# A change to a kernel

A Trainium2 kernel in raw Bass. Each change is traced through the code before it is run; then its result is given, and at the end why.

## The inputs

From the reference program:

~~~python
kernel_name = 'mk_seq_preln_d4_jaxref_r8_9c3d10'
~~~

The reference program's inputs, by name, type and shape:

~~~text
L0_attn_x: float32 [8, 256, 256]
L0_attn_wq: float32 [256, 256]
L0_attn_wk: float32 [256, 256]
L0_attn_wv: float32 [256, 256]
L0_attn_wo: float32 [256, 256]
L0_attn_bo: float32 [256]
L0_ffn_w_gate: float32 [256, 64]
L0_ffn_w_shared_up: float32 [256, 128]
L0_ffn_w_shared_down: float32 [64, 256]
L0_ffn_w_up: float32 [64, 256, 64]
L0_ffn_w_down: float32 [64, 32, 256]
L1_attn_wq: float32 [256, 256]
L1_attn_wk: float32 [256, 256]
L1_attn_wv: float32 [256, 256]
L1_attn_wo: float32 [256, 256]
L1_attn_rel_pos: float32 [127, 8]
L1_ffn_in_gamma: float32 [256]
L1_ffn_in_beta: float32 [256]
L1_ffn_agg_w: float32 [256, 256]
L1_ffn_agg_b: float32 [256]
L1_ffn_pn_gamma: float32 [256]
L1_ffn_pn_beta: float32 [256]
L1_ffn_d1_w: float32 [256, 1024]
L1_ffn_d1_b: float32 [1024]
L1_ffn_d2_w: float32 [1024, 256]
L1_ffn_d2_b: float32 [256]
L1_ffn_bc_w: float32 [256, 256]
L1_ffn_bc_b: float32 [256]
L1_ffn_gate_w: float32 [256, 256]
L1_ffn_gate_b: float32 [256]
L1_ffn_out_gamma: float32 [256]
L1_ffn_out_beta: float32 [256]
L2_attn_wq: float32 [256, 2048]
L2_attn_bq: float32 [2048]
L2_attn_wkv: float32 [256, 1024]
L2_attn_bkv: float32 [1024]
L2_attn_wo: float32 [2048, 256]
L2_ffn_Wsh_up: float32 [2, 256, 128]
L2_ffn_Wsh_down: float32 [2, 128, 256]
L2_ffn_Wrt_up: float32 [16, 256, 128]
L2_ffn_Wrt_down: float32 [16, 128, 256]
L2_ffn_W_router: float32 [256, 16]
L3_attn_Wq: float32 [3072, 256]
L3_attn_Wk: float32 [3072, 256]
L3_attn_Wv: float32 [2048, 256]
L3_attn_Wo: float32 [256, 2048]
L3_ffn_gate_w: float32 [256, 32]
L3_ffn_w_gate: float32 [32, 256, 176]
L3_ffn_w_up: float32 [32, 256, 176]
L3_ffn_w_down: float32 [32, 176, 256]
L3_ffn_sw_gate: float32 [256, 352]
L3_ffn_sw_up: float32 [256, 352]
L3_ffn_sw_down: float32 [352, 256]
~~~

## The kernel

This version passes the check below. Parts that the changes do not touch are left out, as marked.

~~~python
import math
from contextlib import ExitStack
import numpy as np
import concourse.bass as bass
from concourse import mybir
F32 = mybir.dt.float32
F32R = mybir.dt.float32r
BF16 = mybir.dt.bfloat16
I32 = mybir.dt.int32
ALU = mybir.AluOpType
ACT = mybir.ActivationFunctionType
AX = mybir.AxisListType
P = 128
B, S, C = 8, 256, 256
TILES = B * S // P
KT = C // P
QT = S // P
# ... lines 18 to 23 stand in the diff
        return
    eng.wait_ge(sem, value)
class Stage:
    def __init__(self, core):
        self.nc, self.core, self.stack, self.sems = core.nc, core, ExitStack(), []
# ... lines 29 to 36 left out
    def sb(self, name, shape, dtype=F32):
        return self.stack.enter_context(self.nc.sbuf_tensor(self.core.unique(name), shape, dtype))
    def sem(self, name):
        s = self.nc.alloc_semaphore(self.core.unique(name))
        self.sems.append(s)
        return s
class Core:
    def __init__(self, nc, stack):
        self.nc, self.count = nc, 0
        def sb(name, shape, dtype=F32):
            return stack.enter_context(nc.sbuf_tensor(name, shape, dtype))
        self.x = sb("x_sb", [P, TILES, C])
        self.rstd = sb("rstd", [P, TILES])
# ... lines 50 to 55 stand in the diff
                                             for name in ("norm_t_high", "norm_t_low"))
        self.bank = [stack.enter_context(nc.psum_tensor(f"bank{i}", [P, 512], F32)) for i in range(8)]
# ... lines 58 to 60 left out
def load_stage(core, x_in, ident_in):
    nc = core.nc
    with Stage(core) as st:
        loaded, zeroed = st.sem("loaded"), st.sem("zeroed")
        with nc.Block() as block:
            @block.gpsimd
# ... lines 67 to 73 stand in the diff
                sp.dma_start(core.ident[:], ident_in).then_inc(loaded, 16)
# ... lines 75 to 88 left out
def norm_stage(core, early_loads=(), depth=4, eps=1e-5, whole=None, normed=None):
    nc, x = core.nc, core.x
    DEPTH, PART, BY_DVE = depth, 2 * QT, B // 2
    with Stage(core) as st:
# ... lines 93 to 101 left out
        bank = core.bank
        def columns(t, b):
            return t[:, :, b * S:(b + 1) * S]
        with nc.Block() as block:
# ... lines 106 to 110 left out
            def _(pool):
                nc.gpsimd.memset(minus_half[:], -0.5).then_inc(pool_step, 1)
                for n in range(TILES // PART):
                    part = slice(n * PART, (n + 1) * PART)
                    pool.wait_ge(meanvar_ready, (n + 1) * PART)
# ... lines 116 to 203 left out
        self.HG, self.G, self.rope, self.causal, self.scale = heads, groups, rope, causal, scale
# ... lines 205 to 208 left out
        at, self.segment, self.parts = 0, {}, []
        for name, width, s in zip(names, widths, scales):
# ... lines 211 to 213 left out
        self.wo_at, self.width = at, at + heads * C
# ... lines 215 to 224 left out
        self.sums = [i for i, p in enumerate(self.pieces) if p[1]]
def wide_attention_stage(core, cfg, w_in, consts_in):
    nc, x, bank = core.nc, core.x, core.bank
# ... lines 228 to 231 left out
    p_bank, s_bank, t_bank, o_bank, y_bank = bank[0:2], bank[2:4], bank[4], bank[5], bank[6:8]
# ... lines 233 to 247 left out
            zeroed = st.sem("zeroed")
# ... lines 249 to 253 left out
            bias = st.sb("bias", [P, G, HG + 1])
# ... lines 255 to 265 left out
        sums = [st.sb("sums", [P, QT]) for _ in range(2)]
        inv = [st.sb("inv", [P, QT]) for _ in range(2)]
# ... lines 268 to 698 left out
        self.scale = -1 / math.sqrt(self.D)
# ... lines 700 to 708 left out
def narrow_attention_stage(core, cfg, w_in, wo_in, rows_in, table_in, bias_in=None, blanks=None):
    nc, x, bank = core.nc, core.x, core.bank
# ... lines 711 to 713 left out
    W = KT * C
# ... lines 715 to 728 left out
        sums = [st.sb("sums", [P, QT, H]) for _ in range(2)]
        probs = [[st.sb("probs", [P, QT, S]) for _ in range(4)] for _ in range(2)]
        probs_t = [[st.sb("probs_t", [P, NB]) for _ in range(4)] for _ in range(2)]
        inv = st.sb("inv", [P, QT, H])
# ... lines 733 to 741 left out
        zeroed, bias_added = st.sem("zeroed"), st.sem("bias_added")
# ... lines 743 to 1033 left out
    def __init__(self, experts, top, groups, gated, act, router, capacity=None):
        self.E, self.top, self.NG, self.gated, self.act = experts, top, groups, gated, act
        self.router, self.capacity = router, capacity
# ... lines 1037 to 1040 left out
        self.width = self.pick_at + P
def route_stage(core, cfg, w_in, gates_t, consts_in, early_loads):
    nc, bank, E = core.nc, core.bank, cfg.E
    FILL = 8 - cfg.top
    CHUNK = 512
# ... lines 1046 to 1051 left out
        logits_t = [st.sb("logits_t", [E, CHUNK]) for _ in range(2)]
        logits = st.sb("logits", [P, TILES, E])
        scored = st.sb("scored", [P, TILES, E])
# ... lines 1055 to 1058 left out
        total, inv, tile_max = (st.sb(n, [P, TILES]) for n in ("total", "inv", "tile_max"))
        gates = st.sb("gates", [P, TILES, P])
        w_loaded, w_high, w_low = st.sem("w_loaded"), st.sem("w_high"), st.sem("w_low")
        t_done, t_copied = st.sem("t_done"), st.sem("t_copied")
        logits_done, logits_ready = st.sem("logits_done"), st.sem("logits_ready")
        scored_ready, chain, gates_ready = st.sem("scored_ready"), st.sem("chain"), st.sem("gates_ready")
        g_done, g_high, g_low = st.sem("g_done"), st.sem("g_high"), st.sem("g_low")
        shifted_ready = st.sem("shifted_ready")
        if cfg.capacity:
            before = st.sb("before", [P, P])
# ... lines 1069 to 1137 left out
                def after(ins):
                    steps[0] += 1
                    ins.then_inc(chain, 1)
                    dve.wait_ge(chain, steps[0])
                def spread(t, n):
                    return t.rearrange("p (t a) -> p t a", a=1).to_broadcast([P, TILES, n])
# ... lines 1144 to 1219 left out
def experts_stage(core, cfg, w_in, gates_t, staged, w_loaded):
    nc, x, bank, NG = core.nc, core.x, core.bank, cfg.NG
    HALF, STEP = TILES * P // 2, 512
    a_bank, up_bank, pick_bank, y_bank = bank[0:2], bank[2], bank[3], bank[4:8]
    with Stage(core) as st:
# ... lines 1225 to 1260 left out
        with nc.Block() as block:
# ... lines 1262 to 1325 left out
            def _(act):
# ... lines 1327 to 1331 left out
                def work(g):
                    for s in range(2):
# ... lines 1334 to 1339 left out
                        nc.scalar.activation(hidden_parts[s][0][:], hidden[s][:], ACT.Copy).then_inc(hidden_high, 1)
# ... lines 1341 to 1344 left out
            def _(dve):
# ... lines 1346 to 1352 left out
                def add_to_x(c):
                    dve.wait_ge(y_done, c + 1)
                    for i, y in enumerate(y_bank):
                        tile = c * TILES // 2 + 2 * i
                        tiles = x[:, tile:tile + 2, :]
                        ins = nc.vector.tensor_tensor(tiles, y[:].rearrange("p (t c) -> p t c", t=2), tiles, ALU.add)
                    ins.then_inc(y_read, 1)
                def work(g):
                    for s in range(2):
# ... lines 1362 to 1366 left out
                        if cfg.gated:
                            dve.wait_ge(up_done, r + 1)
                            nc.vector.tensor_tensor(hidden[s][:], acted[s][:], up_bank[:], ALU.mult).then_inc(gated_ready, 1)
# ... lines 1370 to 1372 left out
                        nc.vector.tensor_tensor(hidden[s][:], source[:], pick_bank[:], ALU.mult).then_inc(hidden_ready, 1)
# ... lines 1374 to 1383 left out
class SparseExperts:
    def __init__(self, experts, top, hidden, gated, act, router, tiles, shared, sums, crowded):
# ... lines 1386 to 1410 stand in the diff
    def take(self, rows, shape, dtype=F32):
        n = math.prod(shape)
        floats = n if dtype != BF16 else -(-n // 2)
        part = self.tensor[0:rows, self.at:self.at + floats]
        self.at += floats
        if dtype != F32:
            part = part.bitcast(dtype)[:, 0:n]
# ... lines 1418 to 1438 stand in the diff
            self.tile = self.e >= 0
# ... lines 1440 to 1447 left out
    def steps_of(enter, up, turn, leave):
        for first, end in ((0, SHARED), (SHARED, N)):
            for n in range(first, end + 3):
# ... lines 1451 to 1458 stand in the diff
        weights = st.sb("weights", [P, E * W])
        shared = st.sb("shared", [P, max(shared_width, OUT_RING * C)])
        tile_rows = [norm_t[:, i * ROW:(i + 1) * ROW] for i in range(RING)]
        product = [shared[:, i * C:(i + 1) * C] for i in range(OUT_RING)]
        if cfg.crowded:
            rows_at = E * W - TILES * ROW
# ... lines 1465 to 1477 stand in the diff
        chosen = early.take(P, [TILES, E])
        best, slot_best = early.take(P, [TILES, 8]), early.take(P, [TILES, 8])
        total, inv, tile_max = (early.take(P, [TILES]) for _ in range(3))
        earlier = early.take(P, [P])
        earlier_bf, ones_bf = early.take(P, [P], BF16), early.take(P, [P], BF16)
# ... lines 1483 to 1501 stand in the diff
        gate = st.sb("gate", [P, RING])
        x_t = [st.sb("x_t", [P, KT, P]) for _ in range(2)]
        acted = [st.sb("acted", [P, LH]) for _ in range(2)]
# ... lines 1505 to 1511 stand in the diff
        row_normed, rows_ready = st.sem("row_normed"), st.sem("rows_ready")
        dispatched = [st.sem("dispatched") for _ in range(PORTIONS)]
        row_loaded = [st.sem("row_loaded") for _ in range(RING)]
        x_t_done, x_t_copied, gate_ready = st.sem("x_t_done"), st.sem("x_t_copied"), st.sem("gate_ready")
# ... lines 1516 to 1524 stand in the diff
        first_weights = (weights[:, 0:early_weights], weights_in[:, 0:early_weights]) if cfg.crowded else (weights[:], weights_in)
        norm_stage(core, [(router_w[:], router_in, router_loaded)] + [(t[:], source, tables_loaded) for t, source in zip(tables, tables_in)]
                   + [(shared[:, 0:shared_width], shared_in, shared_loaded), (*first_weights, weights_loaded)], whole=norm_kt, normed=normed)
        with nc.Block() as block:
            @block.sync
            def _(sp):
                if cfg.crowded:
                    sp.wait_ge(rows_ready, 1)
# ... lines 1533 to 1562 stand in the diff
                nc.tensor.matmul(count_bank[0:E, 0:P], before_bf[1][:, TILES, :], ones_bf, start=True, stop=True).then_inc(counts_done, 1)
                pe.wait_ge(tiles_ready, 1)
# ... lines 1565 to 1577 stand in the diff
                    for kt in range(KT):
                        ins = nc.tensor.transpose(x_bank[i.e % 2][:, kt * P:(kt + 1) * P], tile_rows[i.e % RING][:, kt * P:(kt + 1) * P],
                                                  core.ident[:])
# ... lines 1581 to 1613 left out
                pe.wait_ge(zeroed, 1)
# ... lines 1615 to 1625 stand in the diff
                    nc.scalar.activation(acted[i.n % 2][:, 0:i.hidden], up_bank[i.n % 2][:, 0:i.hidden], cfg.act)\
                        .then_inc(acted_ready if cfg.gated else hidden_ready, 1)
                def scaled(i):
# ... lines 1629 to 1639 stand in the diff
            def _(dve):
                count = [0]
                def after(ins):
                    count[0] += 1
                    ins.then_inc(chain, 1)
                    dve.wait_ge(chain, count[0])
                def spread(t, n):
                    return t.rearrange("p (t a) -> p t a", a=1).to_broadcast([P, TILES, n])
# ... lines 1648 to 1659 left out
                ins.then_inc(zeroed, 1)
                nc.vector.memset(ones_bf, 1.0)
# ... lines 1662 to 1668 stand in the diff
                    after(nc.vector.memset(group_values[:, :, GROUPS_OF:8], -BIG))
                dve.wait_ge(tables_loaded, 16 * len(tables))
# ... lines 1671 to 1682 stand in the diff
                    choose(group_values, group_replaced, group_chosen, GROUPS_OF, 2)
                    after(nc.vector.tensor_scalar(group_chosen, group_chosen, -MASKED, MASKED, ALU.mult, ALU.add))
# ... lines 1685 to 1702 left out
                dve.wait_ge(scored_ready, 1)
# ... lines 1704 to 1706 left out
                else:
                    after(nc.vector.tensor_tensor(scored, chosen, scored, ALU.mult))
# ... lines 1709 to 1737 stand in the diff
                    nc.vector.scalar_tensor_tensor(picked[:], row[:, SLOTS_AT:SLOTS_AT + E], own_slot[:, i.e:i.e + 1],
                                                   row[:, GATES_AT:GATES_AT + E], ALU.is_equal, ALU.mult,
                                                   accum_out=gate[:, i.e % RING:i.e % RING + 1]).then_inc(gate_ready, 1)
                def gated(i):
                    dve.wait_ge(acted_ready, i.n + 1)
                    need(dve, h_done, i.n - 1)
                    nc.vector.tensor_tensor(hidden[i.n % 2][:, 0:i.hidden], acted[i.n % 2][:, 0:i.hidden],
                                            up_bank[i.n % 2][:, i.hidden:2 * i.hidden], ALU.mult).then_inc(hidden_ready, 1)
# ... lines 1746 to 1750 left out
                def add_shared(i):
# ... lines 1752 to 1781 stand in the diff
    AGG, BC, D1, D2 = 0, KT * C, 2 * KT * C, 2 * KT * C + KT * hidden
    with Stage(core) as st:
# ... lines 1784 to 1786 left out
        rows = st.sb("rows", [B, 6, C])
        columns = st.sb("columns", [P, HB + 2 * KT])
        wide_rows = st.sb("wide_rows", [P, 2, C])
        gate = st.sb("gate", [P, KT, TILES * P])
        last, current, thought, thought_bias = (st.sb(n, [B, C]) for n in ("last", "current", "thought", "thought_bias"))
# ... lines 1792 to 1800 left out
        var_eps, rstd, shift = (st.sb(n, [P, TILES]) for n in ("var_eps", "rstd", "shift"))
        loaded, last_loaded = st.sem("loaded"), st.sem("last_loaded")
        gate_high, gate_low, gate_done, gate_ready = st.sem("gate_high"), st.sem("gate_low"), st.sem("gate_done"), st.sem("gate_ready")
# ... lines 1804 to 1814 left out
        def tiles(t, b):
            return t[:, b * QT:(b + 1) * QT]
        with nc.Block() as block:
# ... lines 1818 to 1940 left out
            def _(dve):
                count = [0]
                def after(ins):
                    count[0] += 1
                    ins.then_inc(chain, 1)
                    dve.wait_ge(chain, count[0])
# ... lines 1947 to 1970 left out
                for n in range(steps):
# ... lines 1972 to 1975 left out
                    nc.vector.tensor_tensor(act_in[:], wide_bank[:, 0:HB * B].rearrange("p (h b) -> p h b", h=HB),
                                            columns[:, 0:HB].rearrange("p (h a) -> p h a", a=1).to_broadcast([P, HB, B]),
                                            ALU.add).then_inc(act_in_ready, 1)
# ... lines 1979 to 1982 left out
                dve.wait_ge(product_done, 2 + 2 * steps)
                nc.vector.tensor_tensor(message_t[:], wide_bank[:, 0:KT * B].rearrange("p (k b) -> p k b", k=KT),
                                        columns[:, HB + KT:HB + 2 * KT].rearrange("p (k a) -> p k a", a=1).to_broadcast([P, KT, B]),
                                        ALU.add).then_inc(message_ready, 1)
# ... lines 1987 to 1999 left out
                def make_shift(b):
                    dve.wait_ge(rstd_ready, b + 1)
                    nc.vector.scalar_tensor_tensor(tiles(shift, b), tiles(meanvar, b)[:, :, 0], -1.0, tiles(rstd, b),
                                                   ALU.mult, ALU.mult).then_inc(shift_ready, 1)
                def finish(b):
# ... lines 2005 to 2009 left out
                    nc.vector.tensor_tensor(tiles(x, b), tiles(x, b), tiles(z, b), ALU.add).then_inc(x_written, 1)
# ... lines 2011 to 2017 left out
def four_layers_kernel(nc, d, out):
    narrow = (NarrowAttention(16, causal=True), NarrowAttention(32, causal=False))
# ... lines 2020 to 2034 stand in the diff
            with Stage(core) as held:
# ... lines 2036 to 2062 left out
    return np.concatenate([np.zeros((P, P), np.float32), later, np.zeros((P, P), np.float32)], axis=1)
# ... lines 2064 to 2071 left out
def rotation_table():
    inv = 1.0 / np.float32(10000.0) ** (np.arange(0, 64, 2, dtype=np.float32) / np.float32(64))
# ... lines 2074 to 2076 left out
    scale = np.float32(1 / 8)
# ... lines 2078 to 2095 left out
        blocks.append(np.concatenate(parts, axis=1))
    return np.stack(blocks)
def hidden_groups(ups, down, owner):
    rows = down.shape[0]
# ... lines 2100 to 2104 left out
    for at in range(0, whole, P):
# ... lines 2106 to 2119 left out
def expert_columns(ups, down):
    rows = down.shape[0]
    down = np.concatenate([down, np.zeros((-rows % P, C), down.dtype)])
    return np.concatenate([by_contraction(np.concatenate(ups, axis=1)), by_contraction(down)], axis=1)
def sparse_weights(i):
# ... lines 2125 to 2127 left out
    parts = [slice(at, at + 176) for at in (0, 176)]
    return {"experts_2": np.concatenate([expert_columns([up[e]], down[e]) for e in range(16)], axis=1),
# ... lines 2130 to 2142 stand in the diff
    def by_tile(w):
        return w.reshape(KT, P, -1).transpose(1, 0, 2)
    n = np.arange(P)
    bias_2, value_bias_2 = wide_biases_2(i)
    return {
# ... lines 2148 to 2154 left out
        "place_1": head_rows(32)[0], "spread_1": head_rows(32)[1],
# ... lines 2156 to 2164 stand in the diff
        "thought_columns": np.concatenate([thought(w).reshape(-1, P) for w in ("d1_b", "gate_b", "bc_b")]).T,
# ... lines 2166 to 2177 left out
~~~

## The check

Each version is built for the chip and then run in the instruction-level simulator with its race detector on. The run must end, and the outputs must be finite and agree with the reference within bounds. A version can fail by a data race, a semaphore race, a deadlock, NaN or inf, wrong values, a read of memory that it has not written, or a refusal by the build. The simulator fills memory that was never written with NaN and refuses most reads of bytes that still belong to an earlier tile.

## Change 1, to the kernel above

~~~diff
--- before.py
+++ after.py
@@ -18,6 +18,7 @@
 BIG = 3.0e38
 MASKED = -1.0e30
 BLANK = 336
+BLANK_TILES = 47
 PAIRS = B // 2
 def need(eng, sem, value):
     if isinstance(value, int) and value <= 0:
@@ -50,6 +51,7 @@
         self.shift = sb("shift", [P, TILES])
         self.ident = sb("ident_sb", [P, P])
         self.blank = sb("blank", [P, BLANK])
+        self.blank_ids = sb("blank_ids", [P, BLANK_TILES], I32)
         self.ident_bf = sb("ident_bf", [P, P], BF16)
         self.split = ExitStack()
         self.norm_t_high, self.norm_t_low = (self.split.enter_context(nc.sbuf_tensor(name, [P, KT, TILES * P], F32R))
@@ -67,7 +69,8 @@
             def _(pool):
                 nc.gpsimd.memset(core.blank[:], 0.0).then_inc(zeroed, 1)
                 pool.wait_ge(zeroed, 1)
-                nc.gpsimd.iota(core.blank[:, C:C + 1].bitcast(I32), [[0, 1]], base=TILES * P, channel_multiplier=1)
+                nc.gpsimd.iota(core.blank[:, BLANK - 1:BLANK].bitcast(I32), [[0, 1]], base=TILES * P, channel_multiplier=1)
+                nc.gpsimd.iota(core.blank_ids[:], [[P, BLANK_TILES]], base=2 * TILES * P, channel_multiplier=1)
             @block.sync
             def _(sp):
                 sp.dma_start(core.x[:], x_in).then_inc(loaded, 16)
@@ -1386,25 +1389,37 @@
         self.E, self.top, self.H, self.gated, self.act = experts, top, hidden, gated, act
         self.router, self.tiles, self.shared, self.sums, self.crowded = router, tiles, shared, sums, crowded
         self.width = self.part_width(hidden)
-        self.row = -(-(C + 1 + 2 * experts) // 16) * 16
+        self.copies = 1 if sums else top
+        self.used = C + 1 + 2 * experts if sums else C + 2
+        self.row = -(-(self.used + (1 if sums else 0)) // 16) * 16
+        self.id_at = self.row - 1 if sums else C
+        assert not sums or self.row == BLANK
     def part_width(self, hidden):
         return KT * hidden * (2 if self.gated else 1) + -(-hidden // P) * C
-SUM_ROWS = TILES * P + P
 class Scratch:
     def __init__(self, core, name, cfg):
         self.cfg = cfg
         self.rows = core.nc.dram_tensor(f"rows_{name}", (cfg.tiles * P, cfg.row), F32).ap()
-        self.sums = [core.nc.dram_tensor(f"sums_{name}_{r}", (SUM_ROWS, C), F32).ap() for r in range(cfg.sums)]
+        if cfg.sums:
+            self.results = [core.nc.dram_tensor(f"sums_{name}_{r}", (TILES * P + P, C), F32).ap() for r in range(cfg.sums)]
+        else:
+            self.results = [core.nc.dram_tensor(f"products_{name}", ((cfg.top * TILES + cfg.tiles) * P, C), F32).ap()]
+            assert cfg.top == 2 and cfg.tiles == BLANK_TILES
         self.blank = core.nc.alloc_semaphore(f"blank_{name}")
-        self.WRITES = 1 + cfg.sums
+        self.blank_rows = core.nc.alloc_semaphore(f"blank_rows_{name}")
+        self.WRITES = cfg.sums or 1
 def write_blanks(core, sp, scratch):
     cfg = scratch.cfg
     sp.dma_start(scratch.rows.rearrange("(i p) r -> p i r", p=P),
                  core.blank[:, 0:cfg.row].rearrange("p (a r) -> p a r", a=1).to_broadcast([P, cfg.tiles, cfg.row]))\
-        .then_inc(scratch.blank, 16)
-    for s in scratch.sums:
-        sp.dma_start(s.rearrange("(i p) c -> p i c", p=P),
-                     core.blank[:, 0:C].rearrange("p (a c) -> p a c", a=1).to_broadcast([P, SUM_ROWS // P, C])).then_inc(scratch.blank, 16)
+        .then_inc(scratch.blank_rows, 16)
+    if cfg.sums:
+        for s in scratch.results:
+            sp.dma_start(s.rearrange("(i p) c -> p i c", p=P),
+                         core.blank[:, 0:C].rearrange("p (a c) -> p a c", a=1).to_broadcast([P, TILES + 1, C])).then_inc(scratch.blank, 16)
+    else:
+        sp.wait_ge(scratch.blank_rows, 16)
+        sp.dma_start(scratch.rows[:, cfg.id_at].rearrange("(i p) -> p i", p=P).bitcast(I32), core.blank_ids[:]).then_inc(scratch.blank, 16)
 class Arena:
     def __init__(self, tensor, at):
         self.tensor, self.at = tensor, at
@@ -1418,21 +1433,26 @@
         if len(shape) == 2:
             part = part.rearrange("p (a b) -> p a b", a=shape[0])
         return part
+QUARTERS = 4
+QUARTER = P // QUARTERS
 def sparse_stage(core, cfg, router_in, weights_in, shared_in, tables_in, scratch):
     nc, x, bank, E, H, TOP = core.nc, core.x, core.bank, cfg.E, cfg.H, cfg.top
-    NT, ROW, W, SUMS = cfg.tiles, cfg.row, cfg.width, cfg.sums
+    NT, ROW, W, SUMS, COPIES = cfg.tiles, cfg.row, cfg.width, cfg.sums, cfg.copies
+    MOST = TILES
     FILL = 8 - TOP
     GROUPS_OF = 4 if cfg.router == "limited" else 0
-    SLOTS_AT, GATES_AT = C + 1, C + 1 + E
+    SLOTS_AT, GATES_AT, ID_AT, GATE_AT = C + 1, C + 1 + E, cfg.id_at, C + 1
     RING, OUT_RING = 12, 8
+    LANES = SUMS or OUT_RING
     PORTIONS = 4
-    PT = TILES // PORTIONS
     x_bank, up_bank, h_bank, y_bank = bank[0:2], bank[2:4], bank[4:6], bank[6:8]
-    logits, count_bank, place_bank = bank[0][:, 0:TILES * E].rearrange("p (t e) -> p t e", t=TILES), bank[0], bank[1][:, 0:TILES * E]
+    logits_bank, back_bank, place_bank, count_bank, number_bank = bank[0], bank[1], bank[2][:, 0:TILES * E], bank[3], bank[0]
     LH = max(H, max(cfg.shared))
     KL = -(-LH // P)
     shared_at = [sum(cfg.part_width(h) for h in cfg.shared[:i]) for i in range(len(cfg.shared))]
     shared_width = sum(cfg.part_width(h) for h in cfg.shared)
+    sends = [(t, k) for k in range(TOP) for t in range(TILES)] if COPIES > 1 else [(t, k) for t in range(TILES) for k in range(TOP)]
+    PART = len(sends) // PORTIONS
     class Item:
         def __init__(self, n):
             self.n, self.e = n, n - len(cfg.shared) * TILES
@@ -1451,8 +1471,8 @@
                 for work, at in ((enter, n), (up, n - 1), (turn, n - 2), (leave, n - 3)):
                     if work and first <= at < end:
                         work(Item(at))
-    def added_before(e):
-        return 16 * (e // SUMS)
+    def landed(e):
+        return 16 * (e // LANES + 1)
     with Stage(core) as st:
         norm_t = st.sb("norm_t", [P, KT * TILES * P])
         norm_kt = norm_t[:].rearrange("p (k t) -> p k t", k=KT)
@@ -1465,13 +1485,15 @@
             early_weights = (rows_at // W - cfg.crowded) * W
             early, late = Arena(weights, early_weights), Arena(weights, rows_at)
         else:
-            early, late = Arena(st.sb("routing", [P, 6 * 1024]), 0), Arena(st.sb("token_rows", [P, TILES * ROW]), 0)
-        in_weights = min(SUMS, E * W // (TILES * C))
-        sums = [weights[:, i * TILES * C:(i + 1) * TILES * C].rearrange("p (t c) -> p t c", t=TILES) for i in range(in_weights)]
-        sums += [st.sb("sums", [P, TILES, C])[:] for _ in range(in_weights, SUMS)]
+            early, late = Arena(st.sb("routing", [P, 7 * 1024]), 0), Arena(st.sb("token_rows", [P, COPIES * TILES * ROW]), 0)
+        RESULTS = SUMS or TOP
+        assert RESULTS * TILES * C <= E * W
+        results = [weights[:, i * TILES * C:(i + 1) * TILES * C].rearrange("p (t c) -> p t c", t=TILES) for i in range(RESULTS)]
         room = Arena(late.tensor, late.at)
         normed = [room.take(P, [QT, C]) for _ in range(4)]
-        rows = late.take(P, [TILES, ROW])
+        rows = [late.take(P, [TILES, ROW]) for _ in range(COPIES)]
+        logits_t = early.take(P, [4 * P])
+        logits = early.take(P, [TILES, E])
         scored = early.take(P, [TILES, E])
         padded = early.take(P, [TILES, E + FILL])
         replaced = early.take(P, [TILES, E + FILL])
@@ -1483,19 +1505,23 @@
         chosen_bf = early.take(P, [TILES, E], BF16)
         before_bf = [early.take(P, [TILES + 1, E], BF16) for _ in range(2)]
         below_bf = early.take(E, [TILES + 1, E], BF16)
-        steps, below = early.take(E, [TILES]), early.take(E, [2, E])
-        over, tiles_of = early.take(E, [TILES]), early.take(E, [1])
+        steps, below = early.take(E, [MOST]), early.take(E, [2, E])
+        over, tiles_of = early.take(E, [MOST]), early.take(E, [1])
         tiles_bf = early.take(E, [P], BF16)
         past, past_bf, numbers = early.take(E, [1]), early.take(E, [NT], BF16), early.take(E, [NT])
         if GROUPS_OF:
             group_values = early.take(P, [TILES, 8 + 6])
             group_replaced = early.take(P, [TILES, 8 + 6])
             group_chosen = early.take(P, [TILES, GROUPS_OF])
+        if SUMS:
+            slots, gates = rows[0][:, :, SLOTS_AT:SLOTS_AT + E], rows[0][:, :, GATES_AT:GATES_AT + E]
+        else:
+            slots, gates, own = (early.take(P, [TILES, E]) for _ in range(3))
         if cfg.crowded:
             assert early.at <= rows_at and late.at <= E * W
-        router_w = st.sb("router_w", [P, KT, E])
+        router_w = st.sb("router_w", [P, KT, QUARTER])
         own_slot = st.sb("own_slot", [P, NT])
-        token = st.sb("token", [P, TILES], I32)
+        token = st.sb("token", [P, COPIES * TILES], I32)
         expert_at = st.sb("expert_at", [1, NT], I32)
         slot = st.sb("slot", [P, TILES, 8], I32)
         picked = st.sb("picked", [P, E])
@@ -1505,7 +1531,7 @@
         hidden = [st.sb("hidden", [P, KL * P]) for _ in range(2)] if cfg.gated else acted
         hidden_t = [st.sb("hidden_t", [P, KL, P]) for _ in range(2)]
         router_loaded, tables_loaded, weights_loaded = st.sem("router_loaded"), st.sem("tables_loaded"), st.sem("weights_loaded")
-        logits_done, padded_ready = st.sem("logits_done"), st.sem("padded_ready")
+        logits_done, logits_copied, back_done, logits_ready = (st.sem(n) for n in ("logits_done", "logits_copied", "back_done", "logits_ready"))
         shifted_ready, scored_ready, chain, chosen_ready = st.sem("shifted_ready"), st.sem("scored_ready"), st.sem("chain"), st.sem("chosen_ready")
         counts_done, tiles_ready, places_done = st.sem("counts_done"), st.sem("tiles_ready"), st.sem("places_done")
         past_ready, numbers_done, expert_ready = st.sem("past_ready"), st.sem("numbers_done"), st.sem("expert_ready")
@@ -1516,9 +1542,9 @@
         up_done, acted_ready, hidden_ready = st.sem("up_done"), st.sem("acted_ready"), st.sem("hidden_ready")
         h_done, h_copied, y_done = st.sem("h_done"), st.sem("h_copied"), st.sem("y_done")
         shared_added, product_ready = st.sem("shared_added"), st.sem("product_ready")
-        added = [st.sem("added") for _ in range(SUMS)]
-        sums_loaded = [st.sem("sums_loaded") for _ in range(SUMS)]
-        zeroed, sum_added = st.sem("zeroed"), st.sem("sum_added")
+        added = [st.sem("added") for _ in range(LANES)]
+        results_loaded = [st.sem("results_loaded") for _ in range(RESULTS)]
+        zeroed, result_added = st.sem("zeroed"), st.sem("result_added")
         shared_loaded = st.sem("shared_loaded")
         WEIGHT_LOADS = 1 + (1 + PORTIONS if cfg.crowded else 0)
         tables = (earlier, steps, below, numbers, own_slot, token)
@@ -1533,30 +1559,40 @@
                     sp.wait_ge(expert_ready, 1)
                     sp.dma_start(weights[:, early_weights:rows_at], weights_in[:, early_weights:rows_at]).then_inc(weights_loaded, 16)
                 for i in range(PORTIONS):
-                    sp.wait_ge(dispatched[i], 16 * TOP * PT)
+                    sp.wait_ge(dispatched[i], 16 * PART)
                     if cfg.crowded:
-                        at = slice(rows_at + i * PT * ROW, rows_at + (i + 1) * PT * ROW)
+                        at = slice(rows_at + i * TILES // PORTIONS * ROW, rows_at + (i + 1) * TILES // PORTIONS * ROW)
                         sp.dma_start(weights[:, at], weights_in[:, at]).then_inc(weights_loaded, 16)
                 sp.wait_ge(up_done, SHARED)
                 for e in range(NT):
                     if e >= RING:
-                        sp.wait_ge(added[(e - RING) % SUMS], added_before(e - RING) + 16)
+                        sp.wait_ge(added[(e - RING) % LANES], landed(e - RING))
                     sp.dma_start(tile_rows[e % RING], scratch.rows[e * P:(e + 1) * P, :]).then_inc(row_loaded[e % RING], 16)
                 sp.wait_ge(y_done, N)
-                for e in range(NT - SUMS, NT):
-                    r = e % SUMS
-                    sp.wait_ge(added[r], added_before(e) + 16)
-                    sp.dma_start(sums[r], scratch.sums[r][0:TILES * P, :].rearrange("(p t) c -> p t c", p=P)).then_inc(sums_loaded[r], 16)
+                if SUMS:
+                    for e in range(NT - SUMS, NT):
+                        r = e % SUMS
+                        sp.wait_ge(added[r], landed(e))
+                        sp.dma_start(results[r], scratch.results[r][0:TILES * P, :].rearrange("(p t) c -> p t c", p=P)).then_inc(results_loaded[r], 16)
+                else:
+                    for e in range(NT - LANES, NT):
+                        sp.wait_ge(added[e % LANES], landed(e))
+                    for k in range(TOP):
+                        sp.dma_start(results[k], scratch.results[0][k * TILES * P:(k + 1) * TILES * P, :].rearrange("(p t) c -> p t c", p=P))\
+                            .then_inc(results_loaded[k], 16)
             @block.tensor
             def _(pe):
                 pe.wait_ge(router_loaded, 16)
-                for t in range(TILES):
-                    for kt in range(KT):
-                        ins = nc.tensor.matmul(logits[:, t, :], norm_kt[:, kt, t * P:(t + 1) * P], router_w[:, kt, :],
-                                               start=(kt == 0), stop=(kt == KT - 1))
+                for kt in range(KT):
+                    for g in range(QUARTERS):
+                        ins = nc.tensor.matmul(logits_bank[g * QUARTER:(g + 1) * QUARTER, :], router_w[:, kt, :],
+                                               norm_kt[:, kt, g * 4 * P:(g + 1) * 4 * P], start=(kt == 0), stop=(kt == KT - 1))
                 ins.then_inc(logits_done, 1)
+                pe.wait_ge(logits_copied, 1)
+                for j in range(4):
+                    ins = nc.tensor.transpose(back_bank[:, j * P:(j + 1) * P], logits_t[:, j * P:(j + 1) * P], core.ident[:])
+                ins.then_inc(back_done, 1)
                 pe.wait_ge(chosen_ready, 1)
-                pe.wait_ge(scored_ready, 1)
                 chosen_row, before_row, below_row = (t.rearrange("p t e -> p (t e)") for t in (chosen_bf, before_bf[1], below_bf))
                 nc.tensor.matmul(place_bank, earlier_bf, chosen_row, start=True, stop=False)
                 nc.tensor.matmul(place_bank, ones_bf, before_row[:, 0:TILES * E], start=False, stop=False)
@@ -1565,13 +1601,13 @@
                 nc.tensor.matmul(place_bank, tiles_bf, below_row[:, 0:TILES * E], start=False, stop=True).then_inc(places_done, 1)
                 nc.tensor.matmul(count_bank[0:E, P:P + 1], below_bf[:, TILES, :], tiles_bf[:, 0:1], start=True, stop=True).then_inc(places_done, 1)
                 pe.wait_ge(past_ready, 1)
-                nc.tensor.matmul(count_bank[0:1, 2 * P:2 * P + NT], ones_bf[0:E, 0:1], past_bf, start=True, stop=True).then_inc(numbers_done, 1)
+                nc.tensor.matmul(number_bank[0:1, 0:NT], ones_bf[0:E, 0:1], past_bf, start=True, stop=True).then_inc(numbers_done, 1)
                 def transpose_rows(i):
                     if not i.tile:
                         return
                     if i.e == 0:
                         pe.wait_ge(expert_ready, 1)
-                        pe.wait_ge(rows_ready, 1)
+                        pe.wait_ge(rows_ready, COPIES)
                         pe.wait_ge(weights_loaded, 16 * WEIGHT_LOADS)
                     pe.wait_ge(row_loaded[i.e % RING], 16 * (i.e // RING + 1))
                     need(pe, x_t_copied, i.e - 1)
@@ -1615,11 +1651,18 @@
                 steps_of(transpose_rows, up, transpose_hidden, down)
             @block.scalar
             def _(act):
-                act.wait_ge(shifted_ready, 1)
-                nc.scalar.activation(scored, scored, ACT.Exp if cfg.router == "softmax" else ACT.Sigmoid).then_inc(scored_ready, 1)
-                for t in range(TILES):
-                    nc.scalar.activation(rows[:, t, 0:C], x[:, t, :], ACT.Identity, bias=core.shift[:, t:t + 1],
-                                         scale=core.rstd[:, t:t + 1]).then_inc(row_normed, 1)
+                act.wait_ge(logits_done, 1)
+                nc.scalar.activation(logits_t, logits_bank[:], ACT.Copy).then_inc(logits_copied, 1)
+                if cfg.router == "softmax":
+                    act.wait_ge(shifted_ready, 1)
+                    nc.scalar.activation(scored, scored, ACT.Exp).then_inc(scored_ready, 1)
+                else:
+                    act.wait_ge(logits_ready, 1)
+                    nc.scalar.activation(scored, logits, ACT.Sigmoid).then_inc(scored_ready, 1)
+                for k in range(COPIES):
+                    for t in range(TILES):
+                        nc.scalar.activation(rows[k][:, t, 0:C], x[:, t, :], ACT.Identity, bias=core.shift[:, t:t + 1],
+                                             scale=core.rstd[:, t:t + 1]).then_inc(row_normed, 1)
                 def activate(i):
                     act.wait_ge(up_done, i.n + 1)
                     need(act, hidden_ready if cfg.gated else h_done, i.n - 1)
@@ -1629,11 +1672,15 @@
                     if not i.tile:
                         return
                     act.wait_ge(y_done, i.n + 1)
-                    act.wait_ge(gate_ready, i.e + 1)
+                    if SUMS:
+                        act.wait_ge(gate_ready, i.e + 1)
+                        scale = gate[:, i.e % RING:i.e % RING + 1]
+                    else:
+                        act.wait_ge(row_loaded[i.e % RING], 16 * (i.e // RING + 1))
+                        scale = tile_rows[i.e % RING][:, GATE_AT:GATE_AT + 1]
                     if i.e >= OUT_RING:
-                        act.wait_ge(added[(i.e - OUT_RING) % SUMS], added_before(i.e - OUT_RING) + 16)
-                    nc.scalar.activation(product[i.e % OUT_RING], y_bank[i.n % 2][:, 0:C], ACT.Copy, scale=gate[:, i.e % RING:i.e % RING + 1])\
-                        .then_inc(product_ready, 1)
+                        act.wait_ge(added[(i.e - OUT_RING) % LANES], landed(i.e - OUT_RING))
+                    nc.scalar.activation(product[i.e % OUT_RING], y_bank[i.n % 2][:, 0:C], ACT.Copy, scale=scale).then_inc(product_ready, 1)
                 act.wait_ge(zeroed, 1)
                 steps_of(None, activate, None, scaled)
             @block.vector
@@ -1662,7 +1709,8 @@
                 nc.vector.memset(before_bf[0][:, 0, :], 0.0)
                 nc.vector.memset(before_bf[1][:, 0, :], 0.0)
                 nc.vector.memset(picked[:], 0.0)
-                nc.vector.memset(rows[:, :, GATES_AT + E:ROW], 0.0)
+                for r in rows:
+                    nc.vector.memset(r[:, :, cfg.used:ROW], 0.0)
                 nc.vector.memset(padded, BIG)
                 if GROUPS_OF:
                     after(nc.vector.memset(group_values, BIG))
@@ -1671,12 +1719,14 @@
                 nc.vector.tensor_copy(earlier_bf, earlier)
                 nc.vector.tensor_copy(below_bf[:, 0:TILES, :], below[:, 0:1, :].to_broadcast([E, TILES, E]))
                 after(nc.vector.tensor_copy(below_bf[:, TILES, :], below[:, 1, :]))
-                dve.wait_ge(logits_done, 1)
+                dve.wait_ge(back_done, 1)
+                copied = nc.vector.tensor_copy(logits.rearrange("p (g j) e -> p g j e", g=QUARTERS),
+                                            back_bank[:].rearrange("p (j g e) -> p g j e", j=4, g=QUARTERS)[:, :, :, 0:E])
+                copied.then_inc(logits_ready, 1)
+                dve.wait_ge(logits_ready, 1)
                 if cfg.router == "softmax":
                     after(nc.vector.tensor_reduce(tile_max, logits, AX.X, ALU.max))
                     nc.vector.tensor_tensor(scored, logits, spread(tile_max, E), ALU.subtract).then_inc(shifted_ready, 1)
-                else:
-                    nc.vector.tensor_copy(scored, logits).then_inc(shifted_ready, 1)
                 if GROUPS_OF:
                     after(nc.vector.tensor_reduce(group_values[:, :, 0:GROUPS_OF], logits.rearrange("p t (g n) -> p t g n", g=GROUPS_OF),
                                                   AX.X, ALU.max))
@@ -1709,29 +1759,41 @@
                     after(nc.vector.tensor_reduce(total, scored, AX.X, ALU.add))
                 after(nc.vector.reciprocal(inv, total))
                 dve.wait_ge(counts_done, 1)
-                after(nc.vector.tensor_tensor(over, count_bank[0:E, 0:1].to_broadcast([E, TILES]), steps, ALU.is_gt))
+                after(nc.vector.tensor_tensor(over, count_bank[0:E, 0:1].to_broadcast([E, MOST]), steps, ALU.is_gt))
                 after(nc.vector.tensor_reduce(tiles_of, over, AX.X, ALU.add))
                 nc.vector.tensor_copy(tiles_bf, tiles_of.to_broadcast([E, P])).then_inc(tiles_ready, 1)
-                nc.vector.tensor_tensor(rows[:, :, GATES_AT:GATES_AT + E], scored, spread(inv, E), ALU.mult)
-                nc.vector.tensor_copy(rows[:, :, C:C + 1].bitcast(I32), token[:].rearrange("p (t a) -> p t a", a=1))
+                nc.vector.tensor_tensor(gates, scored, spread(inv, E), ALU.mult)
+                for k in range(COPIES):
+                    nc.vector.tensor_copy(rows[k][:, :, ID_AT:ID_AT + 1].bitcast(I32),
+                                          token[:, k * TILES:(k + 1) * TILES].rearrange("p (t a) -> p t a", a=1))
                 dve.wait_ge(places_done, 2)
-                slots = rows[:, :, SLOTS_AT:SLOTS_AT + E]
                 after(nc.vector.scalar_tensor_tensor(slots, place_bank.rearrange("p (t e) -> p t e", t=TILES), 1.0, chosen, ALU.add, ALU.mult))
                 for t in range(TILES):
                     ins = nc.vector.max(slot_best[:, t, :], slots[:, t, :])
                 after(ins)
-                nc.vector.tensor_scalar(slot[:], slot_best, -1.0, None, ALU.add).then_inc(rows_ready, 1)
+                ins = nc.vector.tensor_scalar(slot[:], slot_best, -1.0, None, ALU.add)
+                if SUMS:
+                    ins.then_inc(rows_ready, 1)
+                else:
+                    for k in range(TOP):
+                        after(nc.vector.tensor_tensor(own, slots, slot_best[:, :, k:k + 1].to_broadcast([P, TILES, E]), ALU.is_equal))
+                        after(nc.vector.tensor_tensor(own, own, gates, ALU.mult))
+                        nc.vector.tensor_reduce(rows[k][:, :, GATE_AT:GATE_AT + 1].rearrange("p t a -> p (t a)"), own, AX.X, ALU.add)\
+                            .then_inc(rows_ready, 1)
+                        if k + 1 < TOP:
+                            dve.wait_ge(rows_ready, k + 1)
                 after(nc.vector.tensor_copy(past, count_bank[0:E, P:P + 1]))
                 nc.vector.tensor_tensor(past_bf, numbers, past.to_broadcast([E, NT]), ALU.is_ge).then_inc(past_ready, 1)
                 dve.wait_ge(numbers_done, 1)
-                nc.vector.tensor_scalar(expert_at[:], count_bank[0:1, 2 * P:2 * P + NT], float(E - 1), float(W), ALU.min, ALU.mult)\
-                    .then_inc(expert_ready, 1)
+                nc.vector.tensor_scalar(expert_at[:], number_bank[0:1, 0:NT], float(E - 1), float(W), ALU.min, ALU.mult).then_inc(expert_ready, 1)
                 def copy_rows(i):
                     if not i.tile:
                         return
                     dve.wait_ge(x_t_done, i.e + 1)
                     need(dve, up_done, i.n - 1)
                     nc.vector.tensor_copy(x_t[i.e % 2][:], x_bank[i.e % 2][:, 0:C].rearrange("p (k t) -> p k t", k=KT)).then_inc(x_t_copied, 1)
+                    if not SUMS:
+                        return
                     row = tile_rows[i.e % RING]
                     dve.wait_ge(row_loaded[i.e % RING], 16 * (i.e // RING + 1))
                     need(dve, gate_ready, i.e)
@@ -1752,30 +1814,32 @@
                     if i.tile:
                         return
                     dve.wait_ge(y_done, i.n + 1)
-                    dve.wait_ge(row_normed, i.t + 1)
+                    dve.wait_ge(row_normed, (COPIES - 1) * TILES + i.t + 1)
                     need(dve, shared_added, i.n)
                     nc.vector.tensor_tensor(x[:, i.t, :], y_bank[i.n % 2][:, 0:C], x[:, i.t, :], ALU.add).then_inc(shared_added, 1)
                 steps_of(copy_rows, gated if cfg.gated else None, copy_hidden, add_shared)
-                for n, e in enumerate(range(NT - SUMS, NT)):
-                    dve.wait_ge(sums_loaded[e % SUMS], 16)
+                for n, r in enumerate([e % SUMS for e in range(NT - SUMS, NT)] if SUMS else range(TOP)):
+                    dve.wait_ge(results_loaded[r], 16)
                     need(dve, shared_added, SHARED)
-                    need(dve, sum_added, n)
-                    nc.vector.tensor_tensor(x[:], x[:], sums[e % SUMS], ALU.add).then_inc(sum_added, 1)
+                    need(dve, result_added, n)
+                    nc.vector.tensor_tensor(x[:], x[:], results[r], ALU.add).then_inc(result_added, 1)
             @block.gpsimd
             def _(pool):
+                pool.wait_ge(scratch.blank_rows, 16)
                 pool.wait_ge(scratch.blank, 16 * scratch.WRITES)
-                pool.wait_ge(rows_ready, 1)
-                for t in range(TILES):
-                    pool.wait_ge(row_normed, t + 1)
-                    for k in range(TOP):
-                        nc.gpsimd.indirect_dma_start(scratch.rows, bass.IndirectOffsetOnAxis(slot[:, t, k:k + 1], 0), rows[:, t, :], None)\
-                            .then_inc(dispatched[t // PT], 16)
+                for n, (t, k) in enumerate(sends):
+                    copy = k if COPIES > 1 else 0
+                    pool.wait_ge(rows_ready, copy + 1)
+                    pool.wait_ge(row_normed, copy * TILES + t + 1)
+                    nc.gpsimd.indirect_dma_start(scratch.rows, bass.IndirectOffsetOnAxis(slot[:, t, k:k + 1], 0), rows[copy][:, t, :], None)\
+                        .then_inc(dispatched[n // PART], 16)
                 for e in range(NT):
                     pool.wait_ge(product_ready, e + 1)
-                    need(pool, added[e % SUMS], added_before(e))
-                    nc.gpsimd.indirect_dma_start(
-                        scratch.sums[e % SUMS], bass.IndirectOffsetOnAxis(tile_rows[e % RING][:, C:C + 1].bitcast(I32), 0),
-                        product[e % OUT_RING], None, compute_op=ALU.add).then_inc(added[e % SUMS], 16)
+                    if SUMS:
+                        need(pool, added[e % LANES], landed(e) - 16)
+                    ids = tile_rows[e % RING][:, ID_AT:ID_AT + 1].bitcast(I32)
+                    nc.gpsimd.indirect_dma_start(scratch.results[e % len(scratch.results)], bass.IndirectOffsetOnAxis(ids, 0), product[e % OUT_RING], None,
+                                                 compute_op=ALU.add if SUMS else ALU.bypass).then_inc(added[e % LANES], 16)
 def thought_stage(core, w_in, gate_w_in, rows_in, columns_in, wide_rows_in, steps=4, hidden=1024, eps=1e-6):
     nc, x, bank = core.nc, core.x, core.bank
     HB = hidden // P
@@ -2020,15 +2084,15 @@
     wide = {2: WideAttention(4, 4, shared_kv=True, rope=False, causal=True, scale=1 / math.sqrt(P)),
             3: WideAttention(2, 8, shared_kv=False, rope=True, causal=False, scale=1 / math.sqrt(P))}
     experts = {0: Experts(64, 6, d["experts_0"].shape[0], True, ACT.Silu, "sigmoid", capacity=128)}
-    sparse = {2: SparseExperts(16, 2, 128, False, ACT.Gelu, "softmax", 47, (256,), 4, 0),
-              3: SparseExperts(32, 6, 176, True, ACT.Silu, "limited", 127, (176, 176), 3, 4)}
+    sparse = {2: SparseExperts(16, 2, 128, False, ACT.Gelu, "softmax", 47, (256,), 0, 0),
+              3: SparseExperts(32, 6, 176, True, ACT.Silu, "limited", 127, (176, 176), 3, 5)}
     with ExitStack() as stack:
         core = Core(nc, stack)
         scratch = {layer: Scratch(core, layer, cfg) for layer, cfg in sparse.items()}
         load_stage(core, d["x"], d["ident"])
         def sparse_feed_forward(layer):
             sparse_stage(core, sparse[layer], d[f"router_{layer}"], d[f"experts_{layer}"], d[f"shared_{layer}"],
-                         [d["earlier"], d[f"steps_{layer}"], d[f"below_{layer}"], d[f"numbers_{layer}"], d[f"own_slot_{layer}"], d["token"]],
+                         [d["earlier"], d[f"steps_{layer}"], d[f"below_{layer}"], d[f"numbers_{layer}"], d[f"own_slot_{layer}"], d[f"token_{layer}"]],
                          scratch[layer])
         def feed_forward(layer):
             cfg, weights = experts[layer], d[f"experts_{layer}"]
@@ -2130,13 +2194,15 @@
             "shared_2": expert_columns([flat(shared_up)], shared_down.reshape(-1, C)),
             "experts_3": np.concatenate([expert_columns([gate_3[e], up_3[e]], down_3[e]) for e in range(32)], axis=1),
             "shared_3": np.concatenate([expert_columns([shared_gate_3[:, at], shared_up_3[:, at]], shared_down_3[at]) for at in parts], axis=1),
-            **slot_tables(2, 16, 47), **slot_tables(3, 32, 127)}
-def slot_tables(layer, experts, tiles):
+            **slot_tables(2, 16, 47, 2), **slot_tables(3, 32, 127, 1)}
+def slot_tables(layer, experts, tiles, copies):
     e, n = np.arange(experts), np.arange(P)
+    token = np.arange(copies)[None, :, None] * (TILES * P) + np.arange(TILES)[None, None] + n[:, None, None] * TILES
     return {f"steps_{layer}": np.broadcast_to(np.arange(TILES, dtype=np.float32) * P, (experts, TILES)),
             f"below_{layer}": np.stack([(e[:, None] < e) * np.float32(P), (e[:, None] <= e) * np.float32(1)], axis=1).astype(np.float32),
             f"numbers_{layer}": np.broadcast_to(np.arange(tiles, dtype=np.float32), (experts, tiles)),
-            f"own_slot_{layer}": (np.arange(tiles)[None] * P + n[:, None] + 1).astype(np.float32)}
+            f"own_slot_{layer}": (np.arange(tiles)[None] * P + n[:, None] + 1).astype(np.float32),
+            f"token_{layer}": token.reshape(P, -1).astype(np.int32)}
 def layouts(i):
     def thought(n):
         return i[f"L1_ffn_{n}"]
@@ -2156,9 +2222,8 @@
         "relative_1": relative_table(i["L1_attn_rel_pos"]),
         "attention_2": wide_weights_2(i), "bias_2": bias_2, "value_bias_2": value_bias_2, "position": position_encoding(),
         "attention_3": wide_weights_3(i), "rotation": rotation_table(),
-        "router_0": by_tile(i["L0_ffn_w_gate"]), "router_2": by_tile(i["L2_ffn_W_router"]), "router_3": by_tile(i["L3_ffn_gate_w"]),
+        "router_0": by_tile(i["L0_ffn_w_gate"]), "router_2": by_tile(np.pad(i["L2_ffn_W_router"], ((0, 0), (0, 16)))), "router_3": by_tile(i["L3_ffn_gate_w"]),
         **expert_weights(i), **sparse_weights(i),
-        "token": (np.arange(TILES)[None] + n[:, None] * TILES).astype(np.int32),
         "thought_w": np.concatenate([by_contraction(thought(w)) for w in ("agg_w", "bc_w", "d1_w", "d2_w")], axis=1),
         "thought_gate_w": by_tile(thought("gate_w")),
         "thought_rows": np.broadcast_to(np.stack([thought(w) for w in ("in_gamma", "in_beta", "agg_b", "pn_gamma", "pn_beta", "d2_b")]), (B, 6, C)),
~~~

### Trace

1. The diff in order.
 - Core and load stage: new `blank_ids` [128,47] I32; the iota in `blank` moves from column C to 335; a second iota fills `blank_ids`.
 - `SparseExperts`, `Scratch`, `write_blanks`: `copies`, `used`, `row`, `id_at`; one product table for layer 2; new semaphore `blank_rows`; an id-column DMA.
 - Stage setup: logits_bank=bank[0], back_bank=bank[1], place_bank=bank[2], count_bank=bank[3], number_bank=bank[0]; `LANES`, `landed`, `sends`; new takes `logits_t`, `logits`, `slots`, `gates`, `own`.
 - sync: the waits use `LANES`; results are loaded from one or several tables.
 - tensor: transposed logits, then four transposes back.
 - scalar: logits copy, sigmoid straight from `logits`, two row copies, scale taken from the row.
 - vector: copy of back_bank, per-copy gates, renamed final adds.
 - gpsimd: `sends` loop, plain scatter for layer 2.
 - Host: padded router_2, `token_2`, `token_3`, crowded 5.

2. Row layouts. Layer 3: used = 256+1+64 = 321, row = 336, id_at = 335, which equals `BLANK - 1`. Layer 2: used = 258, row = 272, id_at = 256, gate at 257. `core.blank[:, 0:272]` stays zero because the iota sits at 335. The sum tables are blanked from columns 0:256, also zero. In layer 3 the vector memset 321:336 covers column 335, and the id copy follows it on the same queue, behind several `after` waits. That order holds.

3. Blank ids. Value is 4096 + p + 128j, up to 4096+127+5888 = 10111. The table has (32+47)*128 = 10112 rows, so it is in bounds. The zero fill and the id DMA overlap in DRAM; `sp.wait_ge(scratch.blank_rows, 16)` separates them. Pool waits for blank_rows 16 and for blank 16*WRITES: WRITES is 3 with three fills for layer 3, and 1 with one id write for layer 2. Counts agree.
 The destination has a strided last dim: 6016 four-byte runs, about 376 per engine. The Trainium skill's DMA page says such a dim becomes one descriptor per element, which is slow and not illegal, and is far from 65,535. Whether the builder objects to this bitcast is not printed.

4. Is every result row written, since the products table is never zeroed? Ids are k*2048 + 16p + t for k in 0..1, covering 0..4095 once each, and every token sends two copies. 47 tiles hold 4096 rows plus the rounding of 16 experts (32+15). Blank rows go to their own ids. The final load reads only rows 0..4095. No unwritten row is read and no two scatters hit one row.

5. Space in layer 3. E*W = 32*1216 = 38912; rows_at = 33536; early_weights = (27-5)*1216 = 26752, so the arena has 6784 floats. The takes: 512*3, 544*2, 512, 256, 48, 128, 128, 256, 544, 272, then 16+64+16+1+64+1+64+127, then 512: 5633. The assert holds; crowded 4 would have given 5568, which explains the change. Late ends at exactly 38912. Layer 2 takes 4049 of 7168; rows take 2*16*272 = 8704 floats, exactly the allocation; results take 2*4096 = 8192 = E*W. Layer 2 loses two 16 KiB sums. Core grows by 188 bytes; the norm stage's own buffers are left out, so a full total cannot be formed.

6. Logits. Each matmul is K=128, M=32, N=512 into `logits_bank[g*QUARTER:(g+1)*QUARTER, :]`. Four groups are open together in bank 0, with g the inner loop. Does one start clear another's bits? The Trainium skill's PSUM page makes the zero region bank × written quadrant, and each g owns one quadrant. Different column tiles may share a bank. Outputs start at 0/32/64/96. Closed.

7. Transpose back. Scalar copies all 128 rows to `logits_t` after logits_done, so no NaN rows enter the transpose; layer 2's extra 16 rows come from zero-padded weights. back_bank column is j*128 + g*32 + e; token tile is 4g + j. The copy maps "(j g e)" to g, j, e and the destination "(g j)" matches. The vector engine waits back_done, then its own logits_ready before reading.

8. Bank reuse, the sharpest question: `up` writes bank[2:4] for n=0 without an expert_ready wait, and place_bank and count_bank now lie there. PE first passes `pe.wait_ge(past_ready, 1)`. Past_ready comes after the slots instruction that reads place_bank and after the `past` copy from count_bank, both under `after`. So both banks are free. The numbers matmul writes bank 0, whose old logits reader finished at logits_copied; transposes into bank 0 wait expert_ready, after the number_bank read. back_bank was read before chosen_ready. The dropped scored_ready wait on PE is not needed, since PE neither reads nor writes `scored`; `dve.wait_ge(scored_ready, 1)` still orders the vector side.

9. Gates in layer 2. k=0: own = (slots == slot_best[0]), times gates, reduced into rows[0] column 257, rows_ready 1. The vector engine waits rows_ready 1 before k=1 rewrites `own`; then rows_ready 2. Slots, slot_best and gates are complete behind earlier chain waits. Pool's first 16 sends need rows_ready 1 and row_normed 1..16; the last 16 need 2 and 17..32. `slot` precedes the first reduce on the same FIFO queue. The reduce output merges t (step 272) with a size-one dim; the pattern has one step and is expressible, though the builder's rearrange is not printed.

10. Dispatch portions. Layer 3: 96 sends, PART 24, t outer; portion i covers tiles 4i..4i+3, matching `i * TILES // PORTIONS * ROW`. Layer 2: 32 sends, PART 8, each semaphore reaching 128. Sync waits all four.

11. Lanes, layer 2. e=0 raises added[0] to 16. e=8 shares that lane; scalar waits `landed(0)` = 16 before product 8, so pool's e=8 follows the landing. Sync at e=12 waits added[0] ≥ 16, at e=46 waits added[34%8=2] ≥ 80. Last lanes: e=39 lane 7 ≥ 80, e=46 lane 6 ≥ 96. A wait is never met by partial counts of two DMAs. Layer 3 keeps `landed(e) - 16` = 16*(e//3), the old value.

12. Layer 2 row readers. Scalar waits row_loaded before reading column 257; pool's ids follow product_ready, hence that same wait. Sync reloads the slot only after the scatter landed, which follows PE, scalar and pool reads. Skipping the vector gate drops only gate_ready, and scalar no longer waits for it there.

13. `x`. add_shared waits row_normed 16+t+1 in layer 2, so both scalar reads of tile t precede the write. Final adds wait results_loaded, SHARED additions and result_added in order. The weights area is overwritten only after `sp.wait_ge(y_done, N)`.

14. Weighing. No printed line leaves a fault. The riskiest new access is PE's first `up` into the banks that held places and counts, closed by `pe.wait_ge(past_ready, 1)`. What remains is the builder's view of the strided id DMA and the merged size-one dim, and an untotalled space. The forecast is a pass.

Verdict before the run: it passes the check (chance of passing: 73 in 100).

### Result

The version was refused by the build.

~~~text
ValueError: Your last dimension for rows_2 ap.ap=[[272, 128], [34816, 47]] isn't contiguous! This results in O(n) DMAs for 1 element each. Fix or silence with `dma_start(..., allow_slow_non_contiguous=True)` or `with nc.allow_non_contiguous_dma(reason=...)`, which add [1, 1] padding
  line 2105, in four_layers_kernel: narrow_attention_stage(core, narrow[0], d["attention_0"], d["out_0"], [d["place_0"], d["spread_0"]], d["causal_0"], d["out_bias_0"],
  line 773, in narrow_attention_stage: @block.sync
  line 778, in _: write_blanks(core, sp, blanks)
  line 1422, in write_blanks: sp.dma_start(scratch.rows[:, cfg.id_at].rearrange("(i p) -> p i", p=P).bitcast(I32), core.blank_ids[:]).then_inc(scratch.blank, 16)
~~~

## Trying a fix

Trace steps 3 and 14 left this open. The message's `[[272, 128], [34816, 47]]` is the id column of `rows_2`: row pitch 272, tile pitch 128*272 = 34816, and no step of 1. Selecting `cfg.id_at` as an index leaves single elements, which `dma_start` refuses. The repair needs a contiguous last dimension: id column 256 and gate column 257, from pairs in `blank_ids`.

~~~diff
--- before.py
+++ after.py
@@ -52,5 +52,5 @@
         self.ident = sb("ident_sb", [P, P])
         self.blank = sb("blank", [P, BLANK])
-        self.blank_ids = sb("blank_ids", [P, BLANK_TILES], I32)
+        self.blank_ids = sb("blank_ids", [P, BLANK_TILES, 2])
         self.ident_bf = sb("ident_bf", [P, P], BF16)
         self.split = ExitStack()
@@ -68,8 +68,9 @@
             @block.gpsimd
             def _(pool):
+                nc.gpsimd.memset(core.blank_ids[:, :, 1], 0.0)
                 nc.gpsimd.memset(core.blank[:], 0.0).then_inc(zeroed, 1)
                 pool.wait_ge(zeroed, 1)
                 nc.gpsimd.iota(core.blank[:, BLANK - 1:BLANK].bitcast(I32), [[0, 1]], base=TILES * P, channel_multiplier=1)
-                nc.gpsimd.iota(core.blank_ids[:], [[P, BLANK_TILES]], base=2 * TILES * P, channel_multiplier=1)
+                nc.gpsimd.iota(core.blank_ids[:, :, 0].bitcast(I32), [[P, BLANK_TILES]], base=2 * TILES * P, channel_multiplier=1)
             @block.sync
             def _(sp):
@@ -1420,5 +1421,5 @@
     else:
         sp.wait_ge(scratch.blank_rows, 16)
-        sp.dma_start(scratch.rows[:, cfg.id_at].rearrange("(i p) -> p i", p=P).bitcast(I32), core.blank_ids[:]).then_inc(scratch.blank, 16)
+        sp.dma_start(scratch.rows[:, cfg.id_at:cfg.id_at + 2].rearrange("(i p) c -> p i c", p=P), core.blank_ids[:]).then_inc(scratch.blank, 16)
 class Arena:
     def __init__(self, tensor, at):
~~~

The destination now ends in a run of two floats, and the source in a matching pair. Both sides are F32, so the id bits are copied uncast and the blank gates stay zero. The memset and the iota write disjoint words, and the wait counts are unchanged. Core grows by another 188 bytes per partition. The strided iota output and the merged size-one dimension in the gate reduction have not been built yet, nor has the whole space total. A pass is likelier than not. Chance of passing: 68 in 100.

The patched version read memory that it had not written, or went out of bounds.

~~~text
RuntimeError: Attempt to read data for sbuf tensor weights_634 (id: 340) accessed memory that's potentially conflicting with
  - hidden_t_465 (line 39, 
~~~

### A second try, on top of the first

The first fault is gone: the build now succeeds, and a fault it hid shows in the run. The message, cut after `hidden_t_465`, refuses a read in `weights_634`, likely layer 3's `weights`, whose late arena holds `rows`. There `ACT.Identity` fills columns 0:256, `slots` starts at `C + 1` = 257, `gates` ends at 321, and the memset fills 321:336. Column 256 used to take the token; the change moved the id to `id_at` = 335 and wrote nothing in its place. The scatter sends whole 336-column rows, and `normed` covers only the first 2048 of 5376 floats. Trace step 2 missed this hole. Layer 2 fills 256 and 257. The repair must leave no hole: start the slots at C, with `used` 320, so the memset covers 320:336 without another instruction.

~~~diff
--- before.py
+++ after.py
@@ -1392,5 +1392,5 @@
         self.width = self.part_width(hidden)
         self.copies = 1 if sums else top
-        self.used = C + 1 + 2 * experts if sums else C + 2
+        self.used = C + 2 * experts if sums else C + 2
         self.row = -(-(self.used + (1 if sums else 0)) // 16) * 16
         self.id_at = self.row - 1 if sums else C
@@ -1443,5 +1443,5 @@
     FILL = 8 - TOP
     GROUPS_OF = 4 if cfg.router == "limited" else 0
-    SLOTS_AT, GATES_AT, ID_AT, GATE_AT = C + 1, C + 1 + E, cfg.id_at, C + 1
+    SLOTS_AT, GATES_AT, ID_AT, GATE_AT = C, C + E, cfg.id_at, C + 1
     RING, OUT_RING = 12, 8
     LANES = SUMS or OUT_RING
~~~

Layer 3 rows are now written throughout: 0:256 normed, 256:288 slots, 288:320 gates, 320:336 zero with the id at 335. The row length is 321 rounded up to 336, so the `BLANK` assert and the space totals hold. The printed readers take the offsets by name, and layer 2 keeps gate column 257. The risk is a left-out line that uses a fixed offset, or a later fault in layer 3 that this read hid. A pass is likely. Chance of passing: 87 in 100.

The patched version passed the check.

The run confirms the two patches together (no chip ran them). They cure both faults for the check: the id write ends in a contiguous pair, and every column of a layer 3 row has a writer. For the cost that the message names, the first patch only meets the build's test: it still moves 128 × 47 = 6016 short runs, now 8 bytes each instead of 4, and costs a second word per id in `blank_ids`. For the second fault, no printed line uses column 256 of a layer 3 row after the scatter, so by the printed lines the stale word was carried along and changed no result; the patch removes the read that the simulator refused. The waits and the change's aims stay. No run tested the packing of layer 3's columns alone.

## Why change 1 failed

The deciding rule comes from the message: in raw Bass, as here, `dma_start` refuses a pattern whose last dimension is not contiguous, unless the call or its context allows it with `allow_slow_non_contiguous=True` or `nc.allow_non_contiguous_dma(reason=...)`. The Trainium skill's DMA page supports it with the cost, one descriptor per element, and the advice to rearrange. In the earlier kernel the id sat in `core.blank[:, C:C + 1]` and travelled inside a whole-row write, so no printed DMA wrote that column of `scratch.rows` alone. The addresses were right, and the objection is to the last dimension, which is not contiguous and makes transfers of one element each.

The second rule is the simulator's: it refuses most reads of bytes that still belong to an earlier tile, and bytes that an earlier tile left in a new one do so until something writes them through the new tile. The token copy into column C protected layer 3's rows before the change, because each row is scattered whole.

On a chip. The build refuses this version, so no program exists and nothing reaches a chip.

The trace in hindsight. Step 3 had the stride and the count right and then called the cost "slow and not illegal". Its doubt about the builder was placed on the bitcast. Step 14 did list "the builder's view of the strided id DMA" as open, but its "No printed line leaves a fault" is false, and it ranked the bank reuse as the riskier change. The advice to rearrange such a dimension states no refusal, but it was a reason to ask whether the builder checks for one.

Step 2 compared `used`, `row` and `id_at` and checked the order of the memset and the id copy, but it did not list a writer for each column. It looked at where the id arrived and not at the column it left. The second run bore this fault out, and the patched version closes it by starting the slots at C.

To carry over. When a field gets its own DMA into one column of a row table, write out the last dimension's step and, if it is not 1, expect this builder, in raw Bass, to refuse the call unless the slow form is allowed explicitly; look for a neighbouring column that can be written with it as one contiguous run. When a field moves within a row that is sent whole, check that the column it left still has a writer.
